# Multi-level patch embedding, fusion, attention, and a routed mixture of experts

A Trainium2 kernel in raw Bass, and a series of changes to it. Each change is traced through the code, then its result is given.

The kernel gathers level-0 pixels with one-hot matmuls in eight pieces of 512 picks, alternating `bank[0]` and `bank[1]`, while the vector engine builds the one-hots and masks each result into `gathered`. The tensor engine accumulates the level-0 embedding over 16 groups in `bank[4]` and `bank[5]`, and between pieces it transposes, embeds and raises the coarser levels, whose rows come from indirect DMAs on the GpSimd queue. The raised levels are biased into `cat`, fused by matmuls into banks 0 to 3, and passed through normalization and attention. Tokens are then routed to experts, gathered in tiles, put through GELU layers and added into `out` by accumulating scatters. Each engine runs its own instruction stream, and explicit semaphores such as `tok_sb`, `cat_psum`, `cat_sb` and `h_psum` order every handover between engines.

## The inputs

The reference program's inputs, by name, type and shape:

~~~text
x: float32 [2, 3, 64, 64]
L0_tok_W0: float32 [64, 48]
L0_tok_b0: float32 [64]
L0_tok_W1: float32 [64, 192]
L0_tok_b1: float32 [64]
L0_tok_W2: float32 [64, 768]
L0_tok_b2: float32 [64]
L0_tok_Wf: float32 [192, 192]
L0_tok_bf: float32 [192]
L0_tok_idx0: int32 [4096]
L0_tok_idx1: int32 [1024]
L0_tok_idx2: int32 [256]
L0_attn_Wq: float32 [192, 192]
L0_attn_bq: float32 [192]
L0_attn_Wk: float32 [192, 192]
L0_attn_bk: float32 [192]
L0_attn_Wv: float32 [192, 192]
L0_attn_bv: float32 [192]
L0_ffn_router_w: float32 [8, 192]
L0_ffn_w1: float32 [8, 192, 768]
L0_ffn_b1: float32 [8, 768]
L0_ffn_w2: float32 [8, 768, 192]
L0_ffn_b2: float32 [8, 192]
~~~

## The kernel

This version passes the check below. Parts that the changes do not touch are left out, as marked.

~~~python
import numpy as np
import concourse.bass as bass
from concourse import mybir
from contextlib import ExitStack
BATCH, CHANNELS, IMAGE = 2, 3, 64
GROUP = 16
EMBED, LEVELS = 64, 3
MODEL = EMBED * LEVELS
EXPERTS, HIDDEN = 8, 768
SEQ = IMAGE * IMAGE // GROUP
TOKENS = BATCH * SEQ
PATCHES = [4096, 1024, 256]
LEVEL_TOKENS = [n // GROUP for n in PATCHES]
FEATURES = [3, 12, 48]
P = 128
LOW = 256
GATHER_ROWS = 48
B1 = 64
ROWS = B1 + GATHER_ROWS
PICKS = PATCHES[0]
PIECE = 512
PIECES = PICKS // PIECE
SPANS = [(0, 1), (1, 2), (2, 4), (4, 6), (6, 8)]
ROWS_IN = [0, PATCHES[1] // P, PATCHES[2] // P]
SPLIT = [0, GROUP // ROWS_IN[1], GROUP // ROWS_IN[2]]
GF = [0, ROWS_IN[1] * FEATURES[1], ROWS_IN[2] * FEATURES[2]]
TOKEN_TILES = TOKENS // P
C0, C1 = P, MODEL - P
XG = MODEL + C1
ROW = XG + EXPERTS
SLOT_TILES = 2 * TOKENS // P + EXPERTS - 1
TABLE = 2 * (SLOT_TILES // 2 + 1)
FK = HIDDEN // P
NH = HIDDEN // 2
W1 = HIDDEN + NH + FK
FIRST = 2 * TOKENS // P
YS = 4
EPS = 1e-5
K_LOW = 0
K_HIGH = K_LOW + 2
K_TOKEN = K_HIGH + LEVELS
K_HALF = K_TOKEN + TOKEN_TILES
K_ROW = K_HALF + TOKEN_TILES
K_LOWER = K_ROW + 1
K_SIGN = K_LOWER + 1
K_IDENT = K_SIGN + 2
K_TRI = K_IDENT + P
K_IOTA = K_TRI + P
K_UP1 = K_IOTA + P
K_UP2 = K_UP1 + SEQ
K_END = K_UP2 + SEQ
A_Q, A_K, A_V, A_R = 0, MODEL + 1, 2 * (MODEL + 1), 3 * MODEL + 2
A_END = A_R + EXPERTS
def build(nc, xt, idx, rows, row_idx, we, fuse, bf, attn, w1, b1, w2, b2, consts, out):
    F, R, I32, U32, U16, U8, BF = (mybir.dt.float32, mybir.dt.float32r, mybir.dt.int32, mybir.dt.uint32,
                                   mybir.dt.uint16, mybir.dt.uint8, mybir.dt.bfloat16)
    ALU, ACT, AX = mybir.AluOpType, mybir.ActivationFunctionType, mybir.AxisListType
    ctx = ExitStack()
    with ctx:
        def sb(name, shape, dt=F):
            return ctx.enter_context(nc.sbuf_tensor(name, shape, dt))
        def sem(name):
            return ctx.enter_context(nc.semaphore(name))
        z2_dram = nc.dram_tensor("z2_dram", (TOKENS, ROW), F).ap()
        K = sb("K", [P, K_END])
# ... lines 66 to 69 left out
        def cut(space, start, *dims):
            view = space[:, start:start + int(np.prod(dims))]
            names = " ".join("abc"[:len(dims)])
            return view.rearrange(f"p ({names}) -> p {names}", **dict(zip("abc", dims))) if len(dims) > 1 else view
        probs = cut(arena, 0, TOKEN_TILES, SEQ)
        probs_t = cut(arena, 1024, TOKEN_TILES, 2, P)
# ... lines 76 to 81 left out
        ebias = fuse_sb[:, LEVELS * MODEL:LEVELS * (MODEL + 1)]
        t12 = sb("t12", [P, 2, EMBED])
        cat = sb("cat", [P, LEVELS, SEQ])
        bf_sb = sb("bf_sb", [P, MODEL])
        attn0, attn1 = sb("attn0", [C0, A_END]), sb("attn1", [C1 + 1, A_END])
# ... lines 87 to 140 left out
        with ExitStack() as front:
            def fsb(name, shape, dt=F):
                return front.enter_context(nc.sbuf_tensor(name, shape, dt))
# ... lines 144 to 148 left out
            we_sb = fsb("we_sb", [P, GROUP, EMBED])
            row_at = fsb("row_at", [P, sum(ROWS_IN)], I32)
            picked_rows = [None] + [fsb(f"picked_rows{l}", [P, ROWS_IN[l], BATCH * FEATURES[l]]) for l in (1, 2)]
            packed = [None] + [fsb(f"packed{l}", [P, BATCH, GF[l]]) for l in (1, 2)]
            rows_t = [None] + [fsb(f"rows_t{l}", [GF[l], BATCH, P]) for l in (1, 2)]
# ... lines 154 to 162 left out
        bank = [ctx.enter_context(nc.psum_tensor(f"bank{i}", [P, 512], F)) for i in range(8)]
        k_in, kmat_in, wf_in = sem("k_in"), sem("kmat_in"), sem("wf_in")
        x_in, row_at_in = sem("x_in"), sem("row_at_in")
        we_in = [sem(f"we_in{level}") for level in range(LEVELS)]
        rows_in = [None] + [sem(f"rows_in{level}") for level in (1, 2)]
        rows_packed, rows_psum, rows_sb = sem("rows_packed"), sem("rows_psum"), sem("rows_sb")
        attn_in, misc_in, w1_in, w2_in = sem("attn_in"), sem("misc_in"), sem("w1_in"), sem("w2_in")
        pick_in = [sem(f"pick_in{i}") for i in range(len(SPANS))]
        ones_ready, dv, gp_set = sem("ones_ready"), sem("dv"), sem("gp_set")
        xtab_ready, onehot_ready, picked_psum, picked_sb = (sem("xtab_ready"), sem("onehot_ready"),
                                                            sem("picked_psum"), sem("picked_sb"))
        tok_psum, tok_sb, cat_psum, cat_sb = sem("tok_psum"), sem("tok_sb"), sem("cat_psum"), sem("cat_sb")
        qk_psum, qk_sb = sem("qk_psum"), sem("qk_sb")
        h_psum, h_ready, var_ready, rstd_ready = sem("h_psum"), sem("h_ready"), sem("var_ready"), sem("rstd_ready")
# ... lines 177 to 190 left out
        comb_ready, comb_psum, comb_sb, init_psum, init_sb = (sem("comb_ready"), sem("comb_psum"), sem("comb_sb"),
                                                              sem("init_psum"), sem("init_sb"))
        table_loaded = sem("table_loaded")
        b1_in, b1_psum, b1_ready = sem("b1_in"), sem("b1_psum"), sem("b1_ready")
        out_stored = sem("out_stored")
        gather_done = [sem(f"gather_done{i}") for i in range(SLOT_TILES)]
        xt_psum, xt_copied, w1_staged = sem("xt_psum"), sem("xt_copied"), sem("w1_staged")
        up_psum, gelu_done = sem("up_psum"), sem("gelu_done")
        y_psum, y_ready, scatter_done = sem("y_psum"), sem("y_ready"), sem("scatter_done")
        span_of = [i for i, (lo, hi) in enumerate(SPANS) for _ in range(lo, hi)]
        def image(b):
            return slice(SEQ * b, SEQ * (b + 1))
        w1_flat = w1_sb[:, :, :].rearrange("p e f -> p (e f)")
        def up_bank(j, k):
            return bank[4 * (j % 2) + k // 3][:, P * (k % 3):P * (k % 3 + 1)]
        block = ctx.enter_context(nc.Block())
        @block.sync
        def _(sp):
            def load_picks(i):
                lo, hi = (PIECE * n for n in SPANS[i])
                sp.dma_start(picks[:, lo:hi], idx[lo:hi].partition_broadcast(P)).then_inc(pick_in[i], 16)
            sp.dma_start(K[:, 0:K_IDENT], consts[:, 0:K_IDENT]).then_inc(k_in, 16)
            sp.dma_start(xtab[:, :, :], xt).then_inc(x_in, 16)
            for i in range(2):
                load_picks(i)
            f, highs = FEATURES[0], GATHER_ROWS // FEATURES[0]
            src = we[0].rearrange("f g e -> f (g e)")[None, :, :].to_broadcast([highs, f, GROUP * EMBED])
            for b in range(BATCH):
                dst = we_sb[B1 * b:B1 * b + GATHER_ROWS, :, :].rearrange("r g e -> r (g e)")
                sp.dma_start(dst, src).then_inc(we_in[0], 16)
            load_picks(2)
            sp.dma_start(K[:, K_IDENT:K_END], consts[:, K_IDENT:K_END]).then_inc(kmat_in, 16)
            for i in range(3, len(SPANS)):
                load_picks(i)
            for b in range(BATCH):
                sp.dma_start(fuse_sb[B1 * b:B1 * b + EMBED, :], fuse).then_inc(wf_in, 16)
            sp.dma_start(bf_sb[:, :], bf.partition_broadcast(P)).then_inc(wf_in, 16)
            sp.dma_start(attn0[:, :], attn[0:C0, :]).then_inc(attn_in, 16)
            sp.dma_start(attn1[:, :], attn[C0:MODEL + 1, :]).then_inc(attn_in, 16)
            sp.dma_start(b2_sb[:, :], b2).then_inc(misc_in, 16)
            sp.dma_start(b1_rows[:, :], b1.rearrange("e (k p) -> (e k) p", p=P)).then_inc(b1_in, 16)
            sp.wait_ge(rows_in[1], 16 * ROWS_IN[1])
            for e in range(0, EXPERTS, 2):
                w1e = w1[e:e + 2, :, :].rearrange("e c f -> c e f")
                sp.dma_start(w1_sb[:, e:e + 2, 0:HIDDEN], w1e[0:C0, :, :]).then_inc(w1_in, 16)
                for half in range(2):
                    sp.dma_start(w1_sb[C1 * half:C1 * (half + 1), e:e + 2, HIDDEN:HIDDEN + NH],
                                 w1e[C0:MODEL, :, NH * half:NH * (half + 1)]).then_inc(w1_in, 16)
            for e in range(0, EXPERTS, 2):
                sp.dma_start(w2_sb[:, e * FK * MODEL:(e + 2) * FK * MODEL].rearrange("p (k c) -> p k c", c=MODEL),
                             w2[e:e + 2, :, :].rearrange("e (k p) c -> p (e k) c", p=P)).then_inc(w2_in, 16)
            for t in range(TOKEN_TILES):
                sp.wait_ge(z2_ready, t + 1)
                rows = slice(t * P, (t + 1) * P)
                sp.dma_start(z2_dram[rows, 0:MODEL], z2[:, t, :]).then_inc(z2_stored, 16)
                sp.dma_start(z2_dram[rows, MODEL:XG], z2[:, t, C0:MODEL]).then_inc(z2_stored, 16)
            sp.wait_ge(comb_ready, 1)
            sp.dma_start(z2_dram.rearrange("(t p) c -> p t c", p=P)[:, :, XG:ROW],
                         comb[:, :, :]).then_inc(gates_stored, 16)
            for b in range(BATCH):
                sp.wait_ge(init_sb, b + 1)
                sp.dma_start(out.rearrange("(t p) c -> p t c", p=P)[:, 2 * b:2 * b + 2, :],
                             out_init[:, 2 * b:2 * b + 2, :]).then_inc(out_stored, 16)
            sp.wait_ge(out_stored, 16 * BATCH)
        @block.gpsimd
        def _(pool):
            pool.wait_ge(row_at_in, 16)
            col = 0
            for level in (2, 1):
                for i in range(ROWS_IN[level]):
                    nc.gpsimd.indirect_dma_start(
                        out=picked_rows[level][:, i, :], out_offset=None, in_=rows[level],
                        in_offset=bass.IndirectOffsetOnAxis(row_at[:, col:col + 1].bitcast(U32), 0)
                    ).then_inc(rows_in[level], 16)
                    col += 1
            pool.wait_ge(kmat_in, 16)
            nc.gpsimd.tensor_copy(tri_b[:, :], tri).then_inc(gp_set, 1)
            half = K[:, K_HALF:K_HALF + 2]
            def inverse_root(b, variance, done):
                pool.wait_ge(variance, b + 1)
                nc.gpsimd.tensor_tensor(rstd[:, 2 * b:2 * b + 2], vareps[:, 2 * b:2 * b + 2], half,
                                        ALU.pow).then_inc(done, 1)
            for b in range(BATCH):
# ... lines 274 to 276 left out
            def gather(j):
                nc.gpsimd.indirect_dma_start(
                    out=xg[j][:, :], out_offset=None, in_=z2_dram,
                    in_offset=bass.IndirectOffsetOnAxis(gidx[:, j:j + 1].bitcast(U32), 0)
                ).then_inc(gather_done[j], 16)
            def scatter(j):
                nc.gpsimd.indirect_dma_start(
                    out=out, out_offset=bass.IndirectOffsetOnAxis(sidx[:, j:j + 1].bitcast(U32), 0),
                    in_=ys[j % YS][:, :], in_offset=None, bounds_check=TOKENS - 1, oob_is_err=False,
                    compute_op=ALU.add).then_inc(scatter_done, 16)
# ... lines 287 to 296 left out
            pool.wait_ge(expert_ready, 1)
            used = pool.value_load(tiles_used[0:1, 0:1], min_val=FIRST, max_val=SLOT_TILES)
            pool.wait_ge(table_ready, 1)
            pool.wait_ge(out_stored, 16 * BATCH)
            def add_rows(j):
                if j:
                    pool.wait_ge(scatter_done, 16 * j)
                pool.wait_ge(y_ready, j + 1)
                scatter(j)
            for j in range(SLOT_TILES):
                if j < FIRST:
                    add_rows(j)
                else:
                    with pool.If(j < used):
                        add_rows(j)
                if j + FIRST < SLOT_TILES:
                    with pool.If(j + FIRST < used):
                        gather(j + FIRST)
            pool.wait_ge(scatter_done, 16 * used)
            pool.nop()
        @block.scalar
        def _(act):
            act.dma_start(row_at[:, :], row_idx).then_inc(row_at_in, 16)
            act.wait_ge(pick_in[1], 16)
            for level in (2, 1):
                act.dma_start(we_rows[level][:, :, :], we[level]).then_inc(we_in[level], 16)
            act.wait_ge(k_in, 16)
            nc.scalar.activation(egap[:, :], K[:, K_HALF:K_HALF + TOKEN_TILES], ACT.Exp).then_inc(table_loaded, 1)
            for n, level in enumerate((2, 1)):
                act.wait_ge(rows_in[level], 16 * ROWS_IN[level])
                nc.scalar.copy(packed[level][:, :, :].rearrange("p b (i f) -> p b i f", f=FEATURES[level]),
                               picked_rows[level][:, :, :].rearrange("p i (b f) -> p b i f", b=BATCH)
                               ).then_inc(rows_packed, 1)
                act.wait_ge(rows_psum, n + 1)
                nc.scalar.copy(rows_t[level][:, :, :], bank[2 + n][0:GF[level], 0:BATCH * P].rearrange(
                    "p (b t) -> p b t", b=BATCH)).then_inc(rows_sb, 1)
                act.wait_ge(tok_psum, n + 1)
                for b in range(BATCH):
                    r = slice(B1 * b, B1 * b + LEVEL_TOKENS[level])
                    nc.scalar.copy(t12[r, level - 1, :], bank[6 + b][r, EMBED * n:EMBED * (n + 1)]).then_inc(tok_sb, 1)
            act.wait_ge(wf_in, 16 * 3)
            for level in (2, 1):
                act.wait_ge(cat_psum, 3 - level)
                nc.scalar.activation(cat[:, level, :], bank[4 - level][:, SEQ:2 * SEQ], ACT.Identity,
                                     bias=ebias[:, level:level + 1]).then_inc(cat_sb, 1)
            act.wait_ge(cat_psum, 3)
            nc.scalar.activation(cat[0:EMBED, 0, :], bank[4][0:EMBED, 0:SEQ], ACT.Identity,
                                 bias=ebias[0:EMBED, 0:1]).then_inc(l0_cat_sb[0], 1)
            act.wait_ge(qk_psum, 1)
            nc.scalar.mul(qk0[:, :], bank[6][0:C0, 256:257 + MODEL], float(MODEL) ** -0.5).then_inc(qk_sb, 1)
            nc.scalar.mul(qk1[:, :], bank[7][0:C1 + 1, 256:257 + MODEL], float(MODEL) ** -0.5).then_inc(qk_sb, 1)
            act.wait_ge(b1_psum, 1)
            nc.scalar.copy(w1_sb[:, :, HIDDEN + NH:W1],
                           bank[4][:, 0:EXPERTS * FK].rearrange("p (e k) -> p e k", k=FK)).then_inc(b1_ready, 1)
            act.wait_ge(zt_psum, 1)
            nc.scalar.copy(zt0[:, image(0)], bank[2][:, 0:SEQ])
            nc.scalar.copy(zt1[0:C1, image(0)], bank[2][0:C1, SEQ:2 * SEQ]).then_inc(zt_sb[0], 1)
            act.wait_ge(q_psum, 1)
            nc.scalar.copy(qt0[:, image(0)], bank[6][:, 0:SEQ])
            nc.scalar.copy(qt1[:, image(0)], bank[6][0:C1 + 1, SEQ:2 * SEQ]).then_inc(q_sb[0], 1)
            act.wait_ge(v_psum, 1)
            nc.scalar.copy(v_sb[:, 0:2, :], bank[4][:, 0:2 * MODEL]).then_inc(v_ready[0], 1)
            for t in range(TOKEN_TILES):
                act.wait_ge(nmax_ready, t // 2 + 1)
                nc.scalar.activation(probs[:, t, :], bank[t // 2][:, SEQ * (t % 2):SEQ * (t % 2 + 1)], ACT.Exp,
                                     bias=nmax[:, t:t + 1], accum_out=esum[:, t:t + 1]).then_inc(probs_ready, 1)
            act.wait_ge(pt_psum, 2)
            nc.scalar.copy(probs_t[:, 2:4, :, :], bank[3][:, :]).then_inc(pt_sb[1], 1)
            for b in range(BATCH):
                act.wait_ge(z2t_psum, b + 1)
                nc.scalar.copy(z2t0[:, image(b)], bank[6 + b][:, 0:SEQ]).then_inc(z2t_sb[b], 1)
                if b == 0:
                    nc.scalar.copy(z2t1[:, image(b)], bank[2][0:C1, 0:SEQ]).then_inc(z2t_sb[b], 1)
            act.wait_ge(gap_ready, BATCH)
            nc.scalar.activation(egap[:, :], gap[:, :], ACT.Exp).then_inc(egap_ready, 1)
            act.wait_ge(comb_psum, 1)
            nc.scalar.copy(comb_t[:, :], bank[1][0:EXPERTS, :]).then_inc(comb_sb, 1)
            def gelu(j):
                act.wait_ge(up_psum, j + 1)
                if j >= 2:
                    act.wait_ge(y_psum, j - 1)
                for k in range(FK):
                    nc.scalar.activation(hid_t[j % 2][:, k, :], up_bank(j, k), ACT.Gelu,
                                         bias=w1_own[j % 2][:, HIDDEN + NH + k:HIDDEN + NH + k + 1]
                                         ).then_inc(gelu_done, 1)
            act.wait_ge(expert_ready, 1)
            used = act.value_load(tiles_used[0:1, 0:1], min_val=FIRST, max_val=SLOT_TILES)
            for j in range(SLOT_TILES):
                if j < FIRST:
                    gelu(j)
                else:
                    with act.If(j < used):
                        gelu(j)
            act.nop()
        @block.vector
        def _(dve):
            chain = [0]
            def link(ins):
                chain[0] += 1
                ins.then_inc(dv, 1)
                dve.wait_ge(dv, chain[0])
            nc.vector.memset(ones_b[:, :], 1.0).then_inc(ones_ready, 1)
            nc.vector.memset(zt1[C1:C1 + 1, :], 1.0).then_inc(gp_set, 1)
            nc.vector.memset(ones9[:, :], 1.0)
            nc.vector.memset(ntile[:, 0:1], 0).then_inc(gp_set, 1)
            dve.wait_ge(x_in, 16)
            link(nc.vector.tensor_copy(xtab_hi[:, :, :], xtab[:, :, :]))
            nc.vector.tensor_tensor(xtab_lo[:, :, :], xtab[:, :, :], xtab_hi[:, :, :].bitcast(F),
                                    ALU.subtract).then_inc(xtab_ready, 1)
            dve.wait_ge(k_in, 16)
            def make_onehot(n):
                at = slice(PIECE * n, PIECE * (n + 1))
                dve.wait_ge(pick_in[span_of[n]], 16)
                if n >= 2:
                    dve.wait_ge(picked_psum, n - 1)
                for k in range(2):
                    nc.vector.tensor_scalar(onehot[:, n % 2, k, :], pick_bytes[:, at, 0],
                                            K[:, K_LOW + k:K_LOW + k + 1], None,
                                            ALU.is_equal).then_inc(onehot_ready, 1)
            def mask_high(n):
                at = slice(PIECE * n, PIECE * (n + 1))
                dve.wait_ge(picked_psum, n + 1)
                nc.vector.scalar_tensor_tensor(
                    out=gathered[0:ROWS, at], in0=pick_bytes[0:ROWS, at, 1],
                    scalar=K[0:ROWS, K_HIGH:K_HIGH + 1], in1=bank[n % 2][0:ROWS, :],
                    op0=ALU.is_equal, op1=ALU.mult).then_inc(picked_sb, 1)
            make_onehot(0)
            for n in range(1, PIECES):
                make_onehot(n)
                mask_high(n - 1)
            mask_high(PIECES - 1)
            dve.wait_ge(wf_in, 16 * 3)
            dve.wait_ge(cat_psum, 3)
            r = slice(B1, B1 + EMBED)
            nc.vector.tensor_scalar(cat[r, 0, :], bank[5][r, 0:SEQ], ebias[r, 0:1], None,
                                    ALU.add).then_inc(l0_cat_sb[1], 1)
            def statistics(src, b, ready):
                for t in range(2 * b, 2 * b + 2):
                    last = nc.vector.bn_stats(stats[:, t, :], src[:, t, :])
                link(last)
                for t in range(2 * b, 2 * b + 2):
                    last = nc.vector.bn_aggr(mv[:, t, :], stats[:, t, :])
                link(last)
                nc.vector.tensor_scalar(vareps[:, 2 * b:2 * b + 2], mv[:, 2 * b:2 * b + 2, 1], EPS, None,
                                        ALU.add).then_inc(ready, 1)
            def normalize(src, b, rstd_done, dst, done):
                dve.wait_ge(rstd_done, b + 1)
                for t in range(2 * b, 2 * b + 2):
                    nc.vector.tensor_scalar(dst[:, t, :], src[:, t, :], mv[:, t, 0:1], rstd[:, t:t + 1],
                                            ALU.subtract, ALU.mult).then_inc(done, 1)
            def residual(b):
                dve.wait_ge(h_psum, b + 1)
                for t in range(2 * b, 2 * b + 2):
                    last = nc.vector.tensor_tensor(h[:, t, :], bank[t][:, 0:MODEL], bf_sb[:, :], ALU.add)
                link(last)
            residual(0)
            statistics(h, 0, var_ready)
            residual(1)
            normalize(h, 0, rstd_ready, z, z_ready)
            statistics(h, 1, var_ready)
            normalize(h, 1, rstd_ready, z, z_ready)
            dve.wait_ge(gp_set, 3)
            dve.wait_ge(zt_psum, 2)
            nc.vector.tensor_copy(zt0[:, image(1)], bank[3][:, 0:SEQ])
            nc.vector.tensor_copy(zt1[0:C1, image(1)], bank[3][0:C1, SEQ:2 * SEQ]).then_inc(zt_sb[1], 1)
            def negative_maximum(b):
                dve.wait_ge(score_psum, b + 1)
                nc.vector.tensor_reduce(nmax[:, 2 * b:2 * b + 2], bank[b][:, :].rearrange("p (t k) -> p t k", t=2),
                                        AX.X, ALU.max, negate=True).then_inc(nmax_ready, 1)
            negative_maximum(0)
            dve.wait_ge(q_psum, 2)
            nc.vector.tensor_copy(qt0[:, image(1)], bank[7][:, 0:SEQ])
            nc.vector.tensor_copy(qt1[:, image(1)], bank[7][0:C1 + 1, SEQ:2 * SEQ]).then_inc(q_sb[1], 1)
            dve.wait_ge(v_psum, 2)
# ... lines 471 to 474 left out
            def attended_rows(b):
                tiles = slice(2 * b, 2 * b + 2)
                dve.wait_ge(probs_ready, 2 * b + 2)
                link(nc.vector.reciprocal(rsum[:, tiles], esum[:, tiles]))
                dve.wait_ge(pv_psum, b + 1)
                for t in range(2 * b, 2 * b + 2):
                    last = nc.vector.scalar_tensor_tensor(
                        out=h2[:, t, :], in0=bank[4 + b][:, MODEL * (t % 2):MODEL * (t % 2 + 1)],
                        scalar=rsum[:, t:t + 1], in1=h[:, t, :], op0=ALU.mult, op1=ALU.add)
                link(last)
# ... lines 485 to 515 left out
            def weigh(c, dst):
                return nc.vector.tensor_tensor(dst[:, :, :], chosen[:, c, :, :],
                                               wgt[:, c, :, None].to_broadcast([P, TOKEN_TILES, EXPERTS]), ALU.mult)
# ... lines 519 to 559 left out
            def stage(j):
                par = j % 2
                dve.reg_load(expert_of[j % 4], expert[0:1, j:j + 1])
                if j >= 2:
                    dve.wait_ge(up_psum, j - 1)
                    dve.wait_ge(gelu_done, FK * (j - 1))
                e = dve.snap(expert_of[j % 4], min_val=0, max_val=EXPERTS - 1)
                nc.vector.tensor_copy(w1_own[par][:, :], w1_flat[:, bass.ds(e * W1, W1)]).then_inc(w1_staged, 1)
            def copy_rows(j):
                dve.wait_ge(xt_psum, j + 1)
                nc.vector.tensor_copy(xt0[j % 2][:, :], bank[6][:, 0:P])
                nc.vector.tensor_copy(xt1[j % 2][:, :], bank[6][:, P:2 * P]).then_inc(xt_copied, 1)
            def scale_rows(j):
                if j >= YS:
                    dve.wait_ge(scatter_done, 16 * (j - YS + 1))
                dve.wait_ge(y_psum, j + 1)
                e = dve.snap(expert_of[j % 4], min_val=0, max_val=EXPERTS - 1)
                nc.vector.tensor_scalar(ys[j % YS][:, :], bank[7][:, 0:MODEL], xg[j][:, bass.ds(e + XG, 1)], None,
                                        ALU.mult).then_inc(y_ready, 1)
# ... lines 579 to 591 left out
            def advance(j):
                stage(j)
                copy_rows(j)
                scale_rows(j - 2)
            for j in range(2, FIRST):
                advance(j)
            for j in range(FIRST, SLOT_TILES + 2):
                if j < SLOT_TILES:
                    with dve.If(j < used):
                        advance(j)
                    with dve.Else():
                        if j - 2 < FIRST:
                            scale_rows(j - 2)
                        else:
                            with dve.If(j - 2 < used):
                                scale_rows(j - 2)
                            dve.nop()
                else:
                    with dve.If(j - 2 < used):
                        scale_rows(j - 2)
            dve.nop()
        @block.tensor
        def _(pe):
            def keep_warm(n, bank_n):
                for _ in range(n):
                    nc.tensor.matmul(bank[bank_n][:, :], ones_b[:, 0:P], ones_b[:, :], start=True, stop=True)
            pe.wait_ge(ones_ready, 1)
            keep_warm(13, 0)
            def pick(n):
                if n == 0:
                    pe.wait_ge(xtab_ready, 1)
                else:
                    pe.wait_ge(picked_sb, max(n - 1, 1))
                for k in range(2):
                    pe.wait_ge(onehot_ready, 2 * n + k + 1)
                    for part, tab in enumerate((xtab_hi, xtab_lo)):
                        last = nc.tensor.matmul(bank[n % 2][0:ROWS, :], tab[:, k, :], onehot[:, n % 2, k, :],
                                                start=(k == 0 and part == 0), stop=(k == 1 and part == 1))
                last.then_inc(picked_psum, 1)
            def fine_level(groups):
                for g in groups:
                    for b in range(BATCH):
                        r = slice(B1 * b, B1 * b + GATHER_ROWS)
                        c = g * SEQ
                        last = nc.tensor.matmul(bank[4 + b][B1 * b:B1 * b + EMBED, 0:SEQ], we_sb[r, g, :],
                                                gathered[r, c:c + SEQ], start=(g == 0), stop=(g == GROUP - 1))
                return last
            def rows_transposed(level):
                pe.wait_ge(rows_packed, 3 - level)
                for b in range(BATCH):
                    last = nc.tensor.transpose(bank[4 - level][0:GF[level], P * b:P * (b + 1)],
                                               packed[level][:, b, :], ident)
                last.then_inc(rows_psum, 1)
            def coarse_tokens(level):
                n, nt = 2 - level, LEVEL_TOKENS[level]
                pe.wait_ge(we_in[level], 16)
                pe.wait_ge(rows_sb, n + 1)
                for b in range(BATCH):
                    for g in range(SPLIT[level]):
                        last = nc.tensor.matmul(bank[6 + b][B1 * b:B1 * b + nt, EMBED * n:EMBED * (n + 1)],
                                                rows_t[level][:, b, nt * g:nt * (g + 1)], we_rows[level][:, g, :],
                                                start=(g == 0), stop=(g == SPLIT[level] - 1))
                last.then_inc(tok_psum, 1)
            def raise_level(level):
                col = K_UP1 if level == 1 else K_UP2
                pe.wait_ge(tok_sb, 2 * (3 - level))
                for b in range(BATCH):
                    r = slice(B1 * b, B1 * b + LEVEL_TOKENS[level])
                    last = nc.tensor.matmul(bank[4 - level][B1 * b:B1 * (b + 1), SEQ:2 * SEQ], t12[r, level - 1, :],
                                            K[r, col:col + SEQ], start=True, stop=True)
                last.then_inc(cat_psum, 1)
            pick(0)
            keep_warm(4, 7)
            for n in range(PIECES):
                if n + 1 < PIECES:
                    pick(n + 1)
                else:
                    raise_level(1)
                pe.wait_ge(picked_sb, n + 1)
                if n == 0:
                    pe.wait_ge(we_in[0], 16 * BATCH)
                last = fine_level(range(2 * n, 2 * n + 2))
                if n == 3:
                    pe.wait_ge(kmat_in, 16)
                    rows_transposed(2)
                elif n == 4:
                    coarse_tokens(2)
                elif n == 5:
                    raise_level(2)
                    rows_transposed(1)
                elif n == 6:
                    coarse_tokens(1)
            last.then_inc(cat_psum, 1)
            pe.wait_ge(wf_in, 16 * 3)
            pe.wait_ge(cat_sb, 2)
            for level in (2, 1, 0):
                for b in range(BATCH):
                    if level == 0:
                        pe.wait_ge(l0_cat_sb[b], 1)
                    r = slice(B1 * b, B1 * b + EMBED)
                    for half in range(2):
                        last = nc.tensor.matmul(bank[2 * b + half][:, 0:MODEL],
                                                cat[r, level, P * half:P * (half + 1)], wf_sb[r, level, :],
                                                start=(level == 2), stop=(level == 0))
                    if level == 0:
                        last.then_inc(h_psum, 1)
            def transposes(b, src, done, bank_n, signal):
                pe.wait_ge(done, 2 * b + 2)
                for half in range(2):
                    t, c = 2 * b + half, P * half
                    nc.tensor.transpose(bank[bank_n][:, c:c + P], src[:, t, 0:C0], ident)
                    last = nc.tensor.transpose(bank[bank_n][0:C1, SEQ + c:SEQ + c + P], src[:, t, C0:MODEL], ident)
                last.then_inc(signal, 1)
            def queries(b):
                pe.wait_ge(qk_sb, 2)
                pe.wait_ge(zt_sb[b], 1)
                for n, cols in enumerate((slice(0, C0), slice(C0, MODEL + 1))):
                    o = bank[6 + b][0:cols.stop - cols.start, SEQ * n:SEQ * (n + 1)]
                    nc.tensor.matmul(o, qk0[:, cols], zt0[:, image(b)], start=True, stop=False)
                    last = nc.tensor.matmul(o, qk1[:, cols], zt1[:, image(b)], start=False, stop=True)
                last.then_inc(q_psum, 1)
            def values_of(b):
                for half in range(2):
                    t = 2 * b + half
                    o = bank[4 + b][:, MODEL * half:MODEL * (half + 1)]
                    nc.tensor.matmul(o, zt0[:, P * t:P * (t + 1)], wv0[:, :], start=True, stop=False)
                    last = nc.tensor.matmul(o, zt1[:, P * t:P * (t + 1)], wv1[:, :], start=False, stop=True)
                last.then_inc(v_psum, 1)
            def scores(b):
                pe.wait_ge(q_sb[b], 1)
                for half in range(2):
                    t = 2 * b + half
                    o = bank[b][:, SEQ * half:SEQ * (half + 1)]
                    nc.tensor.matmul(o, qt0[:, P * t:P * (t + 1)], zt0[:, image(b)], start=True, stop=False)
                    last = nc.tensor.matmul(o, qt1[:, P * t:P * (t + 1)], zt1[:, image(b)], start=False, stop=True)
                last.then_inc(score_psum, 1)
            def probs_transposed(b):
                for half in range(2):
                    t = 2 * b + half
                    pe.wait_ge(probs_ready, t + 1)
                    for k in range(2):
                        c = P * (2 * half + k)
                        last = nc.tensor.transpose(bank[2 + b][:, c:c + P], probs[:, t, P * k:P * (k + 1)], ident)
                last.then_inc(pt_psum, 1)
            def attended(b):
                pe.wait_ge(v_ready[b], 1)
                pe.wait_ge(pt_sb[b], 1)
                for half in range(2):
                    t = 2 * b + half
                    for k in range(2):
                        last = nc.tensor.matmul(bank[4 + b][:, MODEL * half:MODEL * (half + 1)],
                                                probs_t[:, t, k, :], v_sb[:, 2 * b + k, :],
                                                start=(k == 0), stop=(k == 1))
                last.then_inc(pv_psum, 1)
# ... lines 746 to 769 left out
            keep_warm(2, 3)
            def rows_transposed(b, second):
                pe.wait_ge(z2_ready, 2 * b + 2)
                for half in range(2):
                    t, c = 2 * b + half, P * half
                    nc.tensor.transpose(bank[6 + b][:, c:c + P], z2[:, t, 0:C0], ident)
                    last = nc.tensor.transpose(bank[second][0:C1, c:c + P], z2[:, t, C0:MODEL], ident)
                last.then_inc(z2t_psum, 1)
            def logits_of(b):
                pe.wait_ge(z2t_sb[b], 2)
                for t in range(2 * b, 2 * b + 2):
                    o = bank[4 * b][:, EXPERTS * (t % 2):EXPERTS * (t % 2 + 1)]
                    nc.tensor.matmul(o, z2t0[:, P * t:P * (t + 1)], rw0[:, :], start=True, stop=False)
                    last = nc.tensor.matmul(o, z2t1[:, P * t:P * (t + 1)], rw1[:, :], start=False, stop=True)
                last.then_inc(logit_psum, 1)
            rows_transposed(0, 2)
            keep_warm(3, 3)
            logits_of(0)
            keep_warm(2, 3)
            rows_transposed(1, 1)
            keep_warm(2, 3)
            logits_of(1)
# ... lines 792 to 834 left out
            def transpose_rows(j):
                pe.wait_ge(gather_done[j], 16)
                if j:
                    pe.wait_ge(xt_copied, j)
                nc.tensor.transpose(bank[6][:, 0:P], xg[j][:, 0:C0], ident)
                nc.tensor.transpose(bank[6][:, P:2 * P], xg[j][:, C0:XG], ident).then_inc(xt_psum, 1)
# ... lines 841 to 854 left out
            def down(j):
                par = j % 2
                pe.reg_load(expert_of[par], expert[0:1, j:j + 1])
                own = pe.snap(expert_of[par], min_val=0, max_val=EXPERTS - 1)
                if j:
                    pe.wait_ge(y_ready, j)
                for k in range(FK):
                    pe.wait_ge(gelu_done, FK * j + k + 1)
                    last = nc.tensor.matmul(bank[7][:, 0:MODEL], hid_t[par][:, k, :],
                                            w2_sb[:, bass.ds(own * (FK * MODEL) + k * MODEL, MODEL)],
                                            start=(k == 0), stop=(k == FK - 1))
                last.then_inc(y_psum, 1)
# ... lines 867 to 873 left out
            def advance(j):
                transpose_rows(j)
                down(j - 2)
                up(j)
            for j in range(2, FIRST):
                advance(j)
            for j in range(FIRST, SLOT_TILES + 2):
                if j < SLOT_TILES:
                    with pe.If(j < used):
                        advance(j)
                    with pe.Else():
                        if j - 2 < FIRST:
                            down(j - 2)
                        else:
                            with pe.If(j - 2 < used):
                                down(j - 2)
                            pe.nop()
                else:
                    with pe.If(j - 2 < used):
                        down(j - 2)
            pe.nop()
def kernel(**inputs):
# ... lines 896 to 899 left out
    def patches(level, p):
        side = IMAGE // p
        t = x.reshape(BATCH, CHANNELS, side, p, side, p).transpose(2, 4, 0, 3, 5, 1)
        return t.reshape(PATCHES[level], BATCH, FEATURES[level])
    xt = np.zeros((P, 2, ROWS), x.dtype)
    t = patches(0, 1).reshape(PATCHES[0] // LOW, 2, P, BATCH, FEATURES[0]).transpose(2, 1, 3, 0, 4)
    for b in range(BATCH):
        xt[:, :, B1 * b:B1 * b + GATHER_ROWS] = t[:, :, b].reshape(P, 2, GATHER_ROWS)
    arrays = {"xt": xt, "idx": a["L0_tok_idx0"].reshape(-1, GROUP).T.reshape(-1).astype(np.uint16)}
    arrays["we0"] = a["L0_tok_W0"].reshape(EMBED, GROUP, FEATURES[0]).transpose(2, 1, 0)
    row_idx = []
    for level, p in ((2, 4), (1, 2)):
        n, f = ROWS_IN[level], FEATURES[level]
        arrays[f"rows{level}"] = patches(level, p).reshape(PATCHES[level], BATCH * f)
        at = a[f"L0_tok_idx{level}"].reshape(LEVEL_TOKENS[level], SPLIT[level], n)
# ... lines 915 to 934 left out
    for level, col in ((1, K_UP1), (2, K_UP2)):
# ... lines 936 to 941 left out
        np.add.at(up, (hi, np.arange(SEQ)), pos - lo)
        k[:n, col:col + SEQ] = k[B1:B1 + n, col:col + SEQ] = up
    k[:, K_LOW], k[:, K_LOW + 1] = p, p + P
    for level in range(LEVELS):
        k[:, K_HIGH + level] = (p % B1) // FEATURES[level]
    for t in range(TOKEN_TILES):
        k[:, K_TOKEN + t] = t * P + p + 1
# ... lines 949 to 955 left out
    for name, array in arrays.items():
        array = np.ascontiguousarray(array)
        feeds[f"in_{name}"] = array
        aps[name] = nc.dram_tensor(f"in_{name}", array.shape, mybir.dt.from_np(array.dtype), kind="ExternalInput").ap()
    out = nc.dram_tensor("out", (TOKENS, MODEL), mybir.dt.float32, kind="ExternalOutput").ap()
# ... lines 961 to 965 left out
~~~

## The check

Each version is built for the chip and then run in the instruction-level simulator with its race detector on. The run must end, and the outputs must be finite and agree with the reference within bounds. A version can fail by a data race (a PSUM bank conflict among them), a semaphore race, a deadlock, NaN or inf, wrong values, a read of memory that it has not written, or a refusal by the build. The simulator fills memory that was never written with NaN and refuses most reads of bytes that still belong to an earlier tile.

## Change 1, to the kernel above

~~~diff
--- before.py
+++ after.py
@@ -229,7 +229,6 @@
             sp.dma_start(attn1[:, :], attn[C0:MODEL + 1, :]).then_inc(attn_in, 16)
             sp.dma_start(b2_sb[:, :], b2).then_inc(misc_in, 16)
             sp.dma_start(b1_rows[:, :], b1.rearrange("e (k p) -> (e k) p", p=P)).then_inc(b1_in, 16)
-            sp.wait_ge(rows_in[1], 16 * ROWS_IN[1])
             for e in range(0, EXPERTS, 2):
                 w1e = w1[e:e + 2, :, :].rearrange("e c f -> c e f")
                 sp.dma_start(w1_sb[:, e:e + 2, 0:HIDDEN], w1e[0:C0, :, :]).then_inc(w1_in, 16)
@@ -335,13 +334,15 @@
                     r = slice(B1 * b, B1 * b + LEVEL_TOKENS[level])
                     nc.scalar.copy(t12[r, level - 1, :], bank[6 + b][r, EMBED * n:EMBED * (n + 1)]).then_inc(tok_sb, 1)
             act.wait_ge(wf_in, 16 * 3)
-            for level in (2, 1):
-                act.wait_ge(cat_psum, 3 - level)
-                nc.scalar.activation(cat[:, level, :], bank[4 - level][:, SEQ:2 * SEQ], ACT.Identity,
+            def raised(level, count):
+                act.wait_ge(cat_psum, count)
+                nc.scalar.activation(cat[:, level, :], bank[2 if level == 2 else 6][:, SEQ:2 * SEQ], ACT.Identity,
                                      bias=ebias[:, level:level + 1]).then_inc(cat_sb, 1)
-            act.wait_ge(cat_psum, 3)
+            raised(2, 1)
+            act.wait_ge(cat_psum, 2)
             nc.scalar.activation(cat[0:EMBED, 0, :], bank[4][0:EMBED, 0:SEQ], ACT.Identity,
                                  bias=ebias[0:EMBED, 0:1]).then_inc(l0_cat_sb[0], 1)
+            raised(1, 3)
             act.wait_ge(qk_psum, 1)
             nc.scalar.mul(qk0[:, :], bank[6][0:C0, 256:257 + MODEL], float(MODEL) ** -0.5).then_inc(qk_sb, 1)
             nc.scalar.mul(qk1[:, :], bank[7][0:C1 + 1, 256:257 + MODEL], float(MODEL) ** -0.5).then_inc(qk_sb, 1)
@@ -657,7 +658,7 @@
                 pe.wait_ge(tok_sb, 2 * (3 - level))
                 for b in range(BATCH):
                     r = slice(B1 * b, B1 * b + LEVEL_TOKENS[level])
-                    last = nc.tensor.matmul(bank[4 - level][B1 * b:B1 * (b + 1), SEQ:2 * SEQ], t12[r, level - 1, :],
+                    last = nc.tensor.matmul(bank[2 if level == 2 else 6][B1 * b:B1 * (b + 1), SEQ:2 * SEQ], t12[r, level - 1, :],
                                             K[r, col:col + SEQ], start=True, stop=True)
                 last.then_inc(cat_psum, 1)
             pick(0)
@@ -665,8 +666,6 @@
             for n in range(PIECES):
                 if n + 1 < PIECES:
                     pick(n + 1)
-                else:
-                    raise_level(1)
                 pe.wait_ge(picked_sb, n + 1)
                 if n == 0:
                     pe.wait_ge(we_in[0], 16 * BATCH)
@@ -678,13 +677,14 @@
                     coarse_tokens(2)
                 elif n == 5:
                     raise_level(2)
-                    rows_transposed(1)
-                elif n == 6:
-                    coarse_tokens(1)
             last.then_inc(cat_psum, 1)
+            rows_transposed(1)
+            coarse_tokens(1)
+            raise_level(1)
             pe.wait_ge(wf_in, 16 * 3)
-            pe.wait_ge(cat_sb, 2)
-            for level in (2, 1, 0):
+            for n, level in enumerate((2, 0, 1)):
+                if level:
+                    pe.wait_ge(cat_sb, 3 - level)
                 for b in range(BATCH):
                     if level == 0:
                         pe.wait_ge(l0_cat_sb[b], 1)
@@ -692,8 +692,8 @@
                     for half in range(2):
                         last = nc.tensor.matmul(bank[2 * b + half][:, 0:MODEL],
                                                 cat[r, level, P * half:P * (half + 1)], wf_sb[r, level, :],
-                                                start=(level == 2), stop=(level == 0))
-                    if level == 0:
+                                                start=(n == 0), stop=(n == 2))
+                    if n == 2:
                         last.then_inc(h_psum, 1)
             def transposes(b, src, done, bank_n, signal):
                 pe.wait_ge(done, 2 * b + 2)
~~~

This change moves the level-1 transposes, tokens and raise behind the piece loop, puts the raised rows in `bank[6]`, fuses levels in the order 2, 0, 1, and drops a `rows_in[1]` wait. Two things are to be checked: whether every `cat_psum` wait covers the matmuls whose bank its engine then reads, and whether `bank[6]` is free from `raise_level(1)` until the scalar engine has read it.

`raise_level(2)` at piece 5 raises `cat_psum` to 1, the increment after the loop raises it to 2, and `raise_level(1)` raises it to 3. The second sits on the group-15 matmul into `bank[5]`, and the Trainium skill's TensorE page says matmuls complete in program order, so 2 also covers `bank[4]`. The scalar engine reads `bank[2]` at 1, `bank[4]` at 2 and `bank[6]` at 3; the vector engine reads `bank[5]` at 3. Every wait covers its producer.

`coarse_tokens(1)` writes columns 64:128 of `bank[6]` and `bank[7]`. The scalar copies of both levels raise `tok_sb` to 4, the count `raise_level(1)` awaits before writing columns 256:512, so the earlier reads of `bank[6]` are over. The fusing matmuls that follow write banks 0 to 3. Their level-2 turn waits for `cat_sb` 1, raised by the scalar read of `bank[2]`. Their level-1 turn waits for `cat_sb` 2, raised by the scalar read of `bank[6]`, and every later writer of that bank, `queries` among them, stands behind that wait in the tensor queue. The group opens at `n == 0` and closes at `n == 2`, where `h_psum` rises. The scalar engine keeps its own `rows_in[level]` wait before it reads the gathered rows.

Verdict: it passes the check.

Result: the version passed the check.

## Change 2, on top of change 1

~~~diff
--- before.py
+++ after.py
@@ -427,7 +427,7 @@
                 mask_high(n - 1)
             mask_high(PIECES - 1)
             dve.wait_ge(wf_in, 16 * 3)
-            dve.wait_ge(cat_psum, 3)
+            dve.wait_ge(cat_psum, 2)
             r = slice(B1, B1 + EMBED)
             nc.vector.tensor_scalar(cat[r, 0, :], bank[5][r, 0:SEQ], ebias[r, 0:1], None,
                                     ALU.add).then_inc(l0_cat_sb[1], 1)
~~~

This change lowers the vector engine's `cat_psum` wait from 3 to 2 before it adds the bias to the level-0 rows of `bank[5]`. Two things are to be checked: whether a `cat_psum` count of 2 implies that the last `fine_level` matmul into `bank[5]` has completed, and whether no tensor instruction issued after that count writes `bank[5]` before `l0_cat_sb[1]` is raised.

In the version it starts from, `cat_psum` takes 1 from `raise_level(2)` at piece 5, 2 from `last.then_inc(cat_psum, 1)` after the loop and 3 from `raise_level(1)`. That `last` is what `fine_level` returns at piece 7: `g` 15, `b` 1, a matmul into `bank[5]` with `stop=(g == GROUP - 1)` true. The Trainium skill's TensorE page states that matmuls complete in program order, so a count of 2 means that all 16 groups in `bank[5]` have landed and the accumulation group is closed.

Behind that increment the tensor queue holds `rows_transposed(1)` into `bank[3]`, `coarse_tokens(1)` into `bank[6]` and `bank[7]`, `raise_level(1)` into `bank[6]`, and the fusing matmuls into `bank[2 * b + half]`, banks 0 to 3. None writes `bank[5]`. In the level-0 turn, `b` 1 meets `pe.wait_ge(l0_cat_sb[b], 1)`, raised by this vector addition, and all later tensor work is queued behind it. The other operand, `ebias`, is covered by `dve.wait_ge(wf_in, 16 * 3)`, and the rows written, 64:128 of `cat` level 0, belong to the vector engine alone.

Verdict: it passes the check.

Result: the version passed the check.

## Change 3, to the kernel above

~~~diff
--- before.py
+++ after.py
@@ -229,7 +229,6 @@
             sp.dma_start(attn1[:, :], attn[C0:MODEL + 1, :]).then_inc(attn_in, 16)
             sp.dma_start(b2_sb[:, :], b2).then_inc(misc_in, 16)
             sp.dma_start(b1_rows[:, :], b1.rearrange("e (k p) -> (e k) p", p=P)).then_inc(b1_in, 16)
-            sp.wait_ge(rows_in[1], 16 * ROWS_IN[1])
             for e in range(0, EXPERTS, 2):
                 w1e = w1[e:e + 2, :, :].rearrange("e c f -> c e f")
                 sp.dma_start(w1_sb[:, e:e + 2, 0:HIDDEN], w1e[0:C0, :, :]).then_inc(w1_in, 16)
~~~

This change removes the sync queue's wait on `rows_in[1]`, so the loads of `w1_sb` and `w2_sb` may start before the indirect row gathers finish. Two things are to be checked: whether the bytes of `w1_sb` and `w2_sb` are disjoint from `row_at`, `picked_rows` and other buffers still in use, and whether every later ordering that relied on that wait is held by another semaphore.

The removed wait counted 128: eight level-1 gathers at 16 each. It ordered those gathers and, through `pool.wait_ge(row_at_in, 16)`, the load of `row_at`. The scalar copy of all of `picked_rows[1]` starts on that same count, so the wait never put it ahead of the weight loads. The two level-2 gathers, which read columns 0 and 1 of `row_at` and write `picked_rows[2]`, are issued ahead of the level-1 gathers on the same GpSimd queue and count on `rows_in[2]`, which the sync queue never awaits. Weight bytes shared with `picked_rows[1]` would already be raced over in the kernel above, which passes with the race detector on. `row_at` and both `picked_rows` tensors are opened in the `front` stack, after `w1_sb` and `w2_sb`, which stay open, so the buffers are taken as disjoint.

The weight loads still raise `w1_in` by 12 times 16 and `w2_in` by 4 times 16, so a count on either stands for the same data. The scalar bias copy writes columns `HIDDEN + NH:W1` of `w1_sb`, outside the loaded ones. The reader of the gathered rows keeps its own `act.wait_ge(rows_in[level], 16 * ROWS_IN[level])`. Later sync stores keep their waits on `z2_ready`, `comb_ready` and `init_sb`. No ordering that a reader needs rested on the removed line alone.

Verdict: it passes the check.

Result: the version passed the check.

## Change 4, on top of change 2

~~~diff
--- before.py
+++ after.py
@@ -666,6 +666,8 @@
             for n in range(PIECES):
                 if n + 1 < PIECES:
                     pick(n + 1)
+                else:
+                    raise_level(1)
                 pe.wait_ge(picked_sb, n + 1)
                 if n == 0:
                     pe.wait_ge(we_in[0], 16 * BATCH)
@@ -677,8 +679,9 @@
                     coarse_tokens(2)
                 elif n == 5:
                     raise_level(2)
+                elif n == 6:
+                    rows_transposed(1)
             last.then_inc(cat_psum, 1)
-            rows_transposed(1)
             coarse_tokens(1)
             raise_level(1)
             pe.wait_ge(wf_in, 16 * 3)
~~~

This change issues `rows_transposed(1)` at piece 6 instead of after the loop, and adds a `raise_level(1)` call in the last piece beside the one already after the loop. Two things are to be checked: whether the tensor work that lets `tok_sb` reach 4 is issued ahead of every `raise_level(1)`, and whether a `cat_psum` count of 2 still implies that `fine_level` has finished.

`raise_level(1)` begins with `pe.wait_ge(tok_sb, 2 * (3 - level))`, a count of 4. Each level's round of scalar `t12` copies adds 2. The level-1 round stands behind `act.wait_ge(tok_psum, n + 1)` with `n` 1, and the second `tok_psum` increment is made by `coarse_tokens(1)`, which is called after the piece loop.

The new call sits in piece 7. By then `coarse_tokens(2)` has run at piece 4, so `tok_psum` is 1 and `tok_sb` is 2. `rows_transposed(1)` at piece 6 lets the scalar engine fill `rows_t[1]`, after which it waits for `tok_psum` 2. The tensor queue waits for `tok_sb` 4 with `coarse_tokens(1)` queued behind that wait. Each engine holds what the other needs, and neither moves.

As for `cat_psum`, a count of 2 would now come from the new `raise_level(1)`, ahead of groups 14 and 15 in `bank[4]` and `bank[5]`, while the scalar and vector reads of those banks both wait for 2. This second fault is never met: the tensor queue stops before the new call's matmuls, `cat_psum` stays at 1, and the vector engine waits there too.

Verdict: it deadlocks.

Result: the version deadlocked.

~~~text
DeadlockException: Deadlock detected!
simulate(): machine quiescent with 46 timeline(s) still parked — deadlock:
  core 0 I-140: parked on SemWait { wait: SyncWait { sync_type: semaphore, id: 137, ant_name: Some("var_ready"), wait_mode: sem_ge_imm, wait_value: Some(1), wait_reg: None }, receive_overhead_ns: 35 }
  core 0 I-142: parked on DeviceAcquire { device: Engine { engine: Pool, component: WAIT_STAGE }, role: OTHER, parts: DeviceParts { mask: 65535, mode: 0 } }
  core 0 I-1446: parked on DeviceAcquire { device: Engine { engine: PE, component: WAIT_STAGE }, role: OTHER, parts: DeviceParts { mask: 65535, mode: 0 } }
  core 0 I-1446: parked on SemWait { wait: SyncWait { sync_type: semaphore, id: 130, ant_name: Some("tok_sb"), wait_mode: sem_ge_imm, wait_value: Some(4), wait_reg: None }, receive_overhead_ns: 29 }
[cut]
~~~

## Change 5, on top of change 1

~~~diff
--- before.py
+++ after.py
@@ -229,6 +229,7 @@
             sp.dma_start(attn1[:, :], attn[C0:MODEL + 1, :]).then_inc(attn_in, 16)
             sp.dma_start(b2_sb[:, :], b2).then_inc(misc_in, 16)
             sp.dma_start(b1_rows[:, :], b1.rearrange("e (k p) -> (e k) p", p=P)).then_inc(b1_in, 16)
+            sp.wait_ge(rows_in[1], 16 * ROWS_IN[1])
             for e in range(0, EXPERTS, 2):
                 w1e = w1[e:e + 2, :, :].rearrange("e c f -> c e f")
                 sp.dma_start(w1_sb[:, e:e + 2, 0:HIDDEN], w1e[0:C0, :, :]).then_inc(w1_in, 16)
@@ -677,8 +678,9 @@
                     coarse_tokens(2)
                 elif n == 5:
                     raise_level(2)
+                elif n == 6:
+                    rows_transposed(1)
             last.then_inc(cat_psum, 1)
-            rows_transposed(1)
             coarse_tokens(1)
             raise_level(1)
             pe.wait_ge(wf_in, 16 * 3)
~~~

This change restores the sync queue's `rows_in[1]` wait before the weight loads and issues `rows_transposed(1)` at piece 6 rather than after the piece loop. Two things are to be checked: whether `rows_packed` can reach 2 from work issued before that point in the tensor queue, and whether `bank[3]` is free for the transposes until the scalar engine has copied it into `rows_t`.

`rows_transposed(1)` waits for `rows_packed` 2, and the scalar engine gives the second increment after finishing level 2. That needs `rows_psum` 1 from `rows_transposed(2)` at piece 3 and `tok_psum` 1 from `coarse_tokens(2)` at piece 4, both ahead of piece 6 in the tensor queue. It then needs `rows_in[1]` at 128, raised by GpSimd gathers that wait only for `row_at_in`, a load the scalar queue issues first. The restored sync wait needs the same 128 and stands behind the printed loads of `K`, `picks`, `we_sb` and `fuse_sb`, so it holds back nothing the tensor queue needs here. The count is reachable.

The transposes write `bank[3][0:96, 0:256]`. At piece 7 `fine_level` writes banks 4 and 5; after the loop `coarse_tokens(1)` waits for `rows_sb` 2, which the scalar engine raises with its copy of `bank[3]` into `rows_t[1]`. The raises use `bank[2]` and `bank[6]`, and the first fusing matmul into `bank[3]` is queued behind that wait. Nothing touches `bank[3]` in between. `cat_psum` still counts 1, 2, 3 for level 2, the loop's end and level 1.

Verdict: it passes the check.

Result: the version passed the check.
